# A change to a kernel

A Trainium2 kernel in Tile. Each change is traced through the code before it is run; then its result is given, and at the end why.

## The kernel

This version passes the check below. Parts that the changes do not touch are left out, as marked.

~~~python
import math
from contextlib import ExitStack
import concourse.bass as bass
import concourse.tile as tile
from concourse import mybir
from concourse.masks import make_identity
from concourse._compat import with_exitstack
F32 = mybir.dt.float32
AF = mybir.ActivationFunctionType
ALU = mybir.AluOpType
AX = mybir.AxisListType
PSUM = bass.MemoryType.PSUM
P = 128
EPS = 1e-5
@with_exitstack
def tile_perceiver_layer(
# ... lines 17 to 33 left out
    ln_gamma: bass.AP,
    ln_beta: bass.AP,
    router_wT: bass.AP,
    router_b: bass.AP,
    w1: bass.AP,
    b1: bass.AP,
    w2: bass.AP,
    b2: bass.AP,
    out: bass.AP,
):
    nc = tc.nc
    B, T, D = x.shape
    S = context.shape[1]
    NT = B * T
    NTT = NT // P
    ND = D // P
    H = 8
    HD = D // H
    E = b2.shape[0]
    NP1 = w1.shape[1]
    NP2 = w2.shape[1]
    SB = 512
    NSB = -(-S // SB)
    SCALE = 1.0 / math.sqrt(D / 16)
# ... lines 58 to 71 stand in the diff
        return t
    def load_rows(src, name, pool=const):
        t = pool.tile([P, src.shape[0]], F32, name=name)
        nc.scalar.dma_start(out=t, in_=src.partition_broadcast(P))
        return t
    bq_sb = load_cols(bq, "bq_sb")
    bk_sb = load_cols(bk, "bk_sb")
    bv_sb = load_cols(bv, "bv_sb")
    b1_sb = load_cols(b1, "b1_sb")
    attl_sb = load_rows(att_l, "attl_sb")
    attr_sb = load_rows(att_r, "attr_sb")
    rb_sb = load_rows(router_b, "rb_sb")
    b2_sb = const.tile([E, D], F32, name="b2_sb")
    nc.scalar.dma_start(out=b2_sb, in_=b2)
    rw_sb = const.tile([P, ND, E], F32, name="rw_sb")
    nc.scalar.dma_start(out=rw_sb, in_=router_wT)
    same = const.tile([P, P], F32, name="same")
    nc.gpsimd.memset(same, 0.0)
    for i in range(P // T):
        nc.gpsimd.memset(same[i * T : (i + 1) * T, i * T : (i + 1) * T], 1.0)
    stacked = const.tile([P, T], F32, name="stacked")
    nc.vector.tensor_tensor(stacked, ident[:, 0:T], ident[:, T : 2 * T], ALU.add)
    before = const.tile([P, E, E], F32, name="before")
    nc.gpsimd.memset(before, 0.0)
    for e in range(1, E):
        nc.gpsimd.memset(before[:, e, 0:e], 1.0)
    b1_rows = const.tile([P, b1.shape[1] // P, P], F32, name="b1_rows")
    tri = const.tile([P, P], F32, name="tri")
    nc.gpsimd.memset(tri, 1.0)
    nc.gpsimd.affine_select(
        out=tri, in_=tri, pattern=[[1, P]], compare_op=ALU.is_gt, fill=0.0, base=0,
        channel_multiplier=-1,
    )
    ones = const.tile([P, P], F32, name="ones")
    nc.gpsimd.memset(ones, 1.0)
    first = const.tile([P, E], F32, name="first")
    for e in range(E):
        nc.gpsimd.memset(first[:, e : e + 1], float(e * NT))
    masks = const.tile([P, NTT, E], F32, name="masks")
    place = const.tile([P, NTT, 2], mybir.dt.int32, name="place")
    weight = const.tile([P, NTT, 2], F32, name="weight")
    counts = const.tile([1, E], mybir.dt.int32, name="counts")
    dram = ctx.enter_context(tc.tile_pool(name="dram", bufs=1, space=bass.MemoryType.DRAM))
    sorted_x = dram.tile([E * NT, D], F32, name="sorted_x")
# ... lines 116 to 122 stand in the diff
        t = (early if n % (EARLY + LATE) < EARLY else late).tile([P, PAN], F32, tag="panel", name="panel")
        src = w1[e, i, :, 0, :] if i < NP1 else w2[e, i - NP1].rearrange("p c d -> p (c d)")
# ... lines 125 to 130 stand in the diff
        nc.vector.bn_stats(out=stats, in_=src)
# ... lines 132 to 478 stand in the diff
        cols = ffn.enter_context(tc.tile_pool(name="cols", bufs=2))
        gpool = ffn.enter_context(tc.tile_pool(name="gpool", bufs=2))
        tps = ffn.enter_context(tc.tile_pool(name="tps", bufs=2, space=PSUM))
        hps = ffn.enter_context(tc.tile_pool(name="hps", bufs=3, space=PSUM))
        ops = ffn.enter_context(tc.tile_pool(name="ops", bufs=2, space=PSUM))
        PC = PAN // (2 * ND * P)
        PW = PC * P
        NC1 = NP1 * PC
        NC2 = NC1 // NP2
        NB = NT // P
        engines = [mybir.EngineType.PE, mybir.EngineType.Activation, mybir.EngineType.DVE, mybir.EngineType.Pool]
        def load_rows_of(e, j):
            r = rows.tile([P, D], F32, tag="r", name="r")
            at = e * NT + j * P
            nc.gpsimd.dma_start(out=r, in_=sorted_x[at : at + P, :])
            return r
        def turn(r, tag):
            tr = tps.tile([P, ND, P], F32, tag="t", name="t")
            for k in range(ND):
                nc.tensor.transpose(tr[:, k, :], r[:, k * P : (k + 1) * P], ident)
            xT = cols.tile([P, ND, P], F32, tag=tag, name=tag, bufs=NB - 1 if tag == "xT" else 2)
            nc.vector.tensor_copy(xT, tr)
# ... lines 501 to 504 left out
        def dense(e, j, xT):
            r = load_rows_of(e, j + 1) if j + 1 < NB else None
            g = gpool.tile([P, NC1, P], F32, tag="g", name="g")
            for n in range(NC1):
# ... lines 509 to 512 left out
                for half in range(2):
                    for k in range(ND):
                        nc.tensor.matmul(
# ... lines 516 to 519 left out
                            stop=(k == ND - 1),
                        )
                col = e * 2 * NC1 + n
                nc.scalar.activation(
                    g[:, n, :], h[:, 0, :], AF.Silu, bias=b1_sb[:, col : col + 1]
                )
                nc.vector.scalar_tensor_tensor(
                    g[:, n, :],
                    h[:, 1, :],
                    b1_sb[:, col + NC1 : col + NC1 + 1],
                    g[:, n, :],
                    ALU.add,
                    ALU.mult,
                )
            ahead = turn(r, "xT") if j + 1 < NB else None
            o = ops.tile([P, D], F32, tag="o", name="o")
            for n in range(NC1):
# ... lines 537 to 543 stand in the diff
        def narrow(e, j, xT, s):
            G = P // s
            M = NP1 // G
            W = D // G
            gT = gpool.tile([P, M, PC, P], F32, tag="g", name="gT")
            for m in range(M):
                h = hps.tile([P, 2, PC, P], F32, tag="h", name="hn")
                for k in range(ND):
                    for q in range(G):
                        w = panels[e * NPAN + m * G + q].rearrange("p (k c) -> p k c", k=ND)
                        nc.tensor.matmul(
# ... lines 555 to 558 left out
                            stop=(k == ND - 1),
                        )
                    if k == 0:
                        for half in range(2):
                            for c in range(PC):
                                for q in range(G):
                                    at = e * 2 * NC1 + half * NC1 + (m * G + q) * PC + c
                                    nc.tensor.matmul(
                                        h[q * s : (q + 1) * s, half, c, :],
                                        ident[:, at % P : at % P + 1].to_broadcast([P, s]),
                                        b1_rows[:, at // P, :],
# ... lines 570 to 572 left out
                g = gpool.tile([P, PC, P], F32, tag="gn", name="gn")
                nc.scalar.activation(g, h[:, 0], AF.Silu)
                nc.vector.tensor_tensor(g, h[:, 1], g, ALU.mult)
                tr = tps.tile([P, PC, P], F32, tag="t", name="tn")
                for c in range(PC):
                    nc.tensor.transpose(tr[:, c, :], g[:, c, :], ident)
                nc.vector.tensor_copy(gT[:, m], tr)
            o = ops.tile([P, W], F32, tag="o", name="on")
            for n in range(NC1):
                p, c = divmod(n, PC)
                m, i = divmod(p, G)
                for q in range(G):
                    nc.tensor.matmul(
                        o[q * s : (q + 1) * s, :],
                        gT[:, m, c, i * s : (i + 1) * s],
                        w2_chunk(e, n)[:, q * W : (q + 1) * W],
# ... lines 589 to 595 stand in the diff
                nc.gpsimd.dma_start(
                    out=sorted_y[at : at + s, q * W : (q + 1) * W], in_=y[q * s : (q + 1) * s, :]
                )
        def arm(cond, label):
            return tc.If(cond, label=label, preferred_fallthrough_block=True)
        def foretell(cond, label):
            tc.mark_branch_hint_location(label, hint=cond, engines=[mybir.EngineType.PE])
        def level(e, j, xT):
            n = held[e]
            with arm(n <= j * P + 64, f"narrow_{e}_{j}"):
# ... lines 606 to 618 left out
        held = [
            nc.values_load(counts[0:1, e : e + 1], engines=engines, min_val=0, max_val=NT)
            for e in range(E)
        ]
        asked = EARLY
        firsts = [load_rows_of(e, 0) for e in range(2)]
        xT = turn(firsts[0], "x0")
        for e in range(E):
            while asked < min(E * NPAN, e * NPAN + EARLY + LATE):
                load_panel(asked)
                asked += 1
            if e + 2 < E:
                firsts.append(load_rows_of(e + 2, 0))
            xT_next = turn(firsts[e + 1], "x0") if e + 1 < E else None
            level(e, 0, xT)
            xT = xT_next
        for t in range(NTT):
            for c in range(2):
                y = rows.tile([P, D], F32, tag="r", name="back")
                nc.gpsimd.indirect_dma_start(
                    out=y,
                    out_offset=None,
                    in_=sorted_y,
# ... lines 642 to 650 stand in the diff
    def cols(b):
        return b.reshape(-1, P).T
    w1, w2 = a["L0_ffn_w1"], a["L0_ffn_w2"]
    E, H2, D = w1.shape
    hid = H2 // 2
    w1p = w1.reshape(E, 2, hid // 256, 256, D // P, P).transpose(0, 2, 5, 4, 1, 3)
    w1p = w1p.reshape(E, hid // 256, P, 1, -1)
    w2p = w2.reshape(E, D, hid // 512, 4, P).transpose(0, 2, 4, 3, 1)
    rw = a["L0_ffn_router_w"].T.reshape(D // P, P, E).transpose(1, 0, 2)
    laid = {
        "x": a["x"],
        "context": a["ctx_1024"],
        "wqT": a["L0_xattn_Wq"].T,
        "bq": cols(a["L0_xattn_bq"]),
        "wk": a["L0_xattn_Wk"],
        "bk": cols(a["L0_xattn_bk"]),
        "wvT": a["L0_xattn_Wv"].T,
        "bv": cols(a["L0_xattn_bv"]),
        "woT": a["L0_xattn_Wo"].T,
        "bo": a["L0_xattn_bo"],
        "wlT": a["L0_attn_Wl"].T,
        "wrT": a["L0_attn_Wr"].T,
# ... lines 673 to 685 left out
def kernel(**inputs):
# ... lines 687 to 692 left out
    for name, a in _layout(inputs).items():
        arrays[f"in_{name}_dram"] = a
        args.append(
            nc.dram_tensor(
# ... lines 697 to 699 left out
    shape = inputs["x"].shape
    args.append(nc.dram_tensor("out_0_dram", shape, F32, kind="ExternalOutput").ap())
# ... lines 702 to 705 left out
~~~

## The check

Each version is built for the chip and then run in the instruction-level simulator with its race detector on. The run must end, and the outputs must be finite and agree with the reference within bounds. A version can fail by a data race, a semaphore race, a deadlock, NaN or inf, wrong values, a read of memory that it has not written, or a refusal by the build. The simulator fills memory that was never written with NaN and refuses most reads of bytes that still belong to an earlier tile. Tile gives a tile its slot at its first write; tiles of one tag take their slots in the order in which the code first writes them, while other ready work may be reordered; a deadlock over slots is found when the kernel is built.

## Change 1, to the kernel above

~~~diff
--- before.py
+++ after.py
@@ -58,14 +58,14 @@
     xf = x.flatten_outer_dims()
     outf = out.flatten_outer_dims()
     const = ctx.enter_context(tc.tile_pool(name="const", bufs=1))
-    small = ctx.enter_context(tc.tile_pool(name="small", bufs=4))
-    work = ctx.enter_context(tc.tile_pool(name="work", bufs=2))
+    small = ctx.enter_context(tc.tile_pool(name="small", bufs=2))
     ident = const.tile([P, P], F32, name="ident")
     make_identity(nc, ident)
     eps = const.tile([P, 1], F32, name="eps")
     nc.vector.memset(eps, EPS)
-    xs = const.tile([P, NTT, D], F32, name="xs")
-    nc.sync.dma_start(out=xs, in_=xf.rearrange("(t p) d -> p t d", p=P))
+    xs = [const.tile([P, D], F32, name=f"xs{t}") for t in range(NTT)]
+    for t in range(NTT):
+        nc.sync.dma_start(out=xs[t], in_=xf[t * P : (t + 1) * P, :])
     def load_cols(src, name):
         t = const.tile([P, src.shape[1]], F32, name=name)
         nc.scalar.dma_start(out=t, in_=src)
@@ -116,7 +116,7 @@
     sorted_y = dram.tile([E * NT, D], F32, name="sorted_y")
     NPAN = NP1 + NP2
     PAN = w1.shape[4]
-    EARLY, LATE = 9, 8
+    EARLY, LATE = 11, 6
     panels = {}
     def load_panel(n):
         e, i = divmod(n, NPAN)
@@ -125,6 +125,9 @@
         nc.sync.dma_start(out=t, in_=src)
         panels[n] = t
     def layernorm(dst, src):
+        mean, rstd = moments(src)
+        nc.vector.tensor_scalar(dst, src, mean, rstd, ALU.subtract, ALU.mult)
+    def moments(src):
         stats = small.tile([P, 6], F32, tag="stats", name="stats")
         mv = small.tile([P, 2], F32, tag="mv", name="mv")
         rstd = small.tile([P, 1], F32, tag="rstd", name="rstd")
@@ -132,347 +135,375 @@
         nc.vector.bn_aggr(out=mv, in_=stats)
         nc.scalar.activation(rstd, mv[:, 1:2], AF.Sqrt, bias=eps)
         nc.vector.reciprocal(rstd, rstd)
-        nc.vector.tensor_scalar(dst, src, mv[:, 0:1], rstd, ALU.subtract, ALU.mult)
+        return mv[:, 0:1], rstd
     with ExitStack() as attn:
         wide_const = attn.enter_context(tc.tile_pool(name="wide_const", bufs=1))
-        hT = wide_const.tile([P, ND, NT], F32, name="hT")
-        xr = wide_const.tile([P, NTT, D], F32, name="xr")
+        wpool = attn.enter_context(tc.tile_pool(name="wpool", bufs=5))
+        tok = attn.enter_context(tc.tile_pool(name="tok", bufs=2))
+        wide = attn.enter_context(tc.tile_pool(name="wide", bufs=1))
+        ps = attn.enter_context(tc.tile_pool(name="ps", bufs=3, space=PSUM))
+        cross = ExitStack()
+        cpool = cross.enter_context(tc.tile_pool(name="cpool", bufs=8, side="right"))
+        tpool = cross.enter_context(tc.tile_pool(name="tpool", bufs=2, side="right"))
+        def load_weight(src):
+            t = wpool.tile([P, ND, D], F32, tag="w", name="w")
+            nc.sync.dma_start(out=t, in_=src.rearrange("(k p) e -> p k e", p=P))
+            return t
+        wq_sb = load_weight(wqT)
+        wk_sb = load_weight(wk)
         bo_sb = load_rows(bo, "bo_sb", wide_const)
         gamma_sb = load_rows(ln_gamma, "gamma_sb", wide_const)
         beta_sb = load_rows(ln_beta, "beta_sb", wide_const)
-        wpool = attn.enter_context(tc.tile_pool(name="wpool", bufs=3))
-        ps = attn.enter_context(tc.tile_pool(name="ps", bufs=2, space=PSUM))
-        def load_weight(src, eng):
-            t = wpool.tile([P, ND, D], F32, tag="w", name="w")
-            eng.dma_start(out=t, in_=src.rearrange("(k p) e -> p k e", p=P))
-            return t
-        def transpose_tile(dst, src, t):
+        def turned(src, tag, pool=tok):
             tr = ps.tile([P, ND, P], F32, tag="tr", name="tr")
             for k in range(ND):
                 nc.tensor.transpose(tr[:, k, :], src[:, k * P : (k + 1) * P], ident)
-            nc.vector.tensor_copy(dst[:, :, t * P : (t + 1) * P], tr)
-        def project_T(dst, w, src, bias):
+            dst = pool.tile([P, ND, P], F32, tag=tag, name=tag)
+            nc.vector.tensor_copy(dst, tr)
+            return dst
+        def project_T(w, src):
+            mm = ps.tile([P, ND, P], F32, tag="mm", name="mm")
             for m in range(ND):
-                mm = ps.tile([P, NT], F32, tag="mm", name="mm", bufs=3)
                 for k in range(ND):
                     nc.tensor.matmul(
-                        mm,
+                        mm[:, m, :],
                         w[:, k, m * P : (m + 1) * P],
                         src[:, k, :],
                         start=(k == 0),
                         stop=(k == ND - 1),
                     )
-                if bias is None:
-                    nc.vector.tensor_copy(dst[:, m, :], mm)
-                else:
-                    nc.scalar.activation(
-                        dst[:, m, :], mm, AF.Identity, bias=bias[:, m : m + 1]
-                    )
-        def project(w, src, t):
-            mm = ps.tile([P, D], F32, tag="mm", name="mm", bufs=3)
+            return mm
+        def project(w, src):
+            mm = ps.tile([P, D], F32, tag="mm", name="mm")
             for k in range(ND):
                 nc.tensor.matmul(
-                    mm,
-                    src[:, k, t * P : (t + 1) * P],
-                    w[:, k, :],
-                    start=(k == 0),
-                    stop=(k == ND - 1),
+                    mm, src[:, k, :], w[:, k, :], start=(k == 0), stop=(k == ND - 1)
                 )
             return mm
-        with ExitStack() as cross:
-            cpool = cross.enter_context(tc.tile_pool(name="cpool", bufs=7))
-            tpool = cross.enter_context(tc.tile_pool(name="tpool", bufs=2))
-            one = cross.enter_context(tc.tile_pool(name="one", bufs=1))
-            for i in range(b1.shape[1] // P):
-                tr = ps.tile([P, P], F32, tag="tr", name="tr")
-                nc.tensor.transpose(tr, b1_sb[:, i * P : (i + 1) * P], ident)
-                nc.vector.tensor_copy(b1_rows[:, i, :], tr)
-            wq_sb = load_weight(wqT, nc.sync)
-            wk_sb = load_weight(wk, nc.sync)
-            wv_sb = load_weight(wvT, nc.gpsimd)
-            wo_sb = load_weight(woT, nc.gpsimd)
-            for t in range(NTT):
-                xn = work.tile([P, D], F32, tag="xn", name="xn")
-                layernorm(xn, xs[:, t, :])
-                transpose_tile(hT, xn, t)
-            qT = one.tile([P, ND, NT], F32, tag="qT", name="qT")
-            project_T(qT, wq_sb, hT, bq_sb)
-            qkT = one.tile([P, ND, NT], F32, tag="qkT", name="qkT")
-            project_T(qkT, wk_sb, qT, None)
-            qb = one.tile([P, NTT], F32, tag="qb", name="qb")
-            qb_ps = ps.tile([P, NTT], F32, tag="sc", name="qb_ps")
-            for t in range(NTT):
+        def add_bias(dst, mm, bias):
+            for m in range(ND):
+                nc.scalar.activation(dst[:, m, :], mm[:, m, :], AF.Identity, bias=bias[:, m : m + 1])
+        qks, qbs = [], []
+        def queries(t):
+            xn = tok.tile([P, D], F32, tag="xr", name="xn")
+            layernorm(xn, xs[t])
+            hT = turned(xn, "hT")
+            qT = tok.tile([P, ND, P], F32, tag="vT", name="qT", bufs=1)
+            add_bias(qT, project_T(wq_sb, hT), bq_sb)
+            qk = tok.tile([P, ND, P], F32, tag="qk", name="qk", bufs=NTT)
+            nc.vector.tensor_copy(qk, project_T(wk_sb, qT))
+            qb_ps = ps.tile([P, 1], F32, tag="sc", name="qb_ps", bufs=2)
+            for k in range(ND):
+                nc.tensor.matmul(
+                    qb_ps, qT[:, k, :], bk_sb[:, k : k + 1], start=(k == 0), stop=(k == ND - 1)
+                )
+            qb = small.tile([P, 1], F32, tag="qb", name="qb", bufs=NTT)
+            nc.vector.tensor_scalar(qb, qb_ps, SCALE, None, ALU.mult)
+            qks.append(qk)
+            qbs.append(qb)
+        cs, scs, mxs, waiting, issued = {}, {}, {}, [], []
+        def in_line(ins):
+            if issued:
+                tc.add_manual_dep(
+                    ins.ins,
+                    issued[-1].ins.name,
+                    mybir.DependencyInfo(
+                        mybir.DependencyClass.NoSync, mybir.DependencyReason.DATA
+                    ),
+                    reason="order of the cross-attention",
+                )
+            issued.append(ins)
+        def load_context(t, j):
+            n = min(SB, S - j * SB)
+            for i in range(2):
+                src = context[2 * t + i, j * SB : j * SB + n, :]
+                if n == SB:
+                    c = cpool.tile([P, SB // P, D], F32, tag="c", name="c")
+                    nc.sync.dma_start(out=c, in_=src.rearrange("(c p) d -> p c d", p=P))
+                else:
+                    assert n <= P
+                    c = cpool.tile([P, 1, D], F32, tag="cl", name="cl", bufs=3)
+                    nc.sync.dma_start(out=c[:n, 0, :], in_=src)
+                cs[t, j, i] = c
+        def scores(t, j):
+            n = min(SB, S - j * SB)
+            if j == 0:
+                scs[t] = tpool.tile([P, S], F32, tag="sc", name="sc", bufs=2)
+                mxs[t] = small.tile([P, NSB], F32, tag="mx", name="mx")
+            sc_ps = ps.tile([P, SB], F32, tag="sc", name="sc_ps", bufs=2)
+            def product(k, cT):
+                for i in range(2):
+                    in_line(
+                        nc.tensor.matmul(
+                            sc_ps[i * T : (i + 1) * T, :n],
+                            qks[t][:, k, i * T : (i + 1) * T],
+                            cT[i],
+                            start=(k == 0),
+                            stop=(k == ND - 1),
+                        )
+                    )
+                if k == ND - 1:
+                    blk = scs[t][:, j * SB : j * SB + n]
+                    nc.scalar.activation(blk, sc_ps[:, :n], AF.Identity, bias=qbs[t], scale=SCALE)
+                    nc.vector.tensor_reduce(mxs[t][:, j : j + 1], blk, AX.X, ALU.max)
+            def copy(i, dst, tr):
+                if i:
+                    nc.scalar.copy(dst, tr)
+                else:
+                    nc.vector.tensor_copy(dst, tr)
+            if n == SB:
                 for k in range(ND):
-                    nc.tensor.matmul(
-                        qb_ps[:, t : t + 1],
-                        qT[:, k, t * P : (t + 1) * P],
-                        bk_sb[:, k : k + 1],
-                        start=(k == 0),
-                        stop=(k == ND - 1),
-                    )
-            nc.vector.tensor_scalar(qb, qb_ps, SCALE, None, ALU.mult)
-            for t in range(NTT):
-                cs = {}
-                for j in range(NSB):
+                    cT = tpool.tile([P, 2, SB], F32, tag="cT", name="cT", bufs=4)
+                    for i in range(2):
+                        tr = ps.tile([P, SB], F32, tag="tr", name="tr")
+                        for c in range(SB // P):
+                            in_line(
+                                nc.tensor.transpose(
+                                    tr[:, c * P : (c + 1) * P],
+                                    cs[t, j, i][:, c, k * P : (k + 1) * P],
+                                    ident,
+                                )
+                            )
+                        copy(i, cT[:, i, :], tr)
+                    if waiting:
+                        waiting.pop(0)()
+                    waiting.append(lambda k=k, cT=cT: product(k, [cT[:, 0, :], cT[:, 1, :]]))
+            else:
+                cT = tpool.tile([P, 2, ND, n], F32, tag="cT", name="cT", bufs=4)
+                for i in range(2):
+                    tr = ps.tile([P, ND, n], F32, tag="tr", name="tr")
+                    for k in range(ND):
+                        in_line(
+                            nc.tensor.transpose(
+                                tr[:, k, :], cs[t, j, i][:n, 0, k * P : (k + 1) * P], ident[:n, :n]
+                            )
+                        )
+                    copy(i, cT[:, i], tr)
+                if waiting:
+                    waiting.pop(0)()
+                for k in range(ND):
+                    waiting.append(lambda k=k: product(k, [cT[:, 0, k, :], cT[:, 1, k, :]]))
+        def all_waiting():
+            while waiting:
+                waiting.pop(0)()
+        def average(t):
+            nmax = small.tile([P, 1], F32, tag="nmax", name="nmax")
+            nc.vector.tensor_reduce(nmax, mxs[t], AX.X, ALU.max, negate=True)
+            ssum = small.tile([P, 1], F32, tag="ssum", name="ssum")
+            nc.scalar.activation(scs[t], scs[t], AF.Exp, bias=nmax, accum_out=ssum)
+            rsum = small.tile([P, 1], F32, tag="rsum", name="rsum")
+            nc.vector.reciprocal(rsum, ssum)
+            av = ps.tile([P, D], F32, tag="mm", name="av")
+            pTs = {}
+            for j in range(NSB + 1):
+                if j < NSB:
                     n = min(SB, S - j * SB)
-                    for i in range(2):
-                        src = context[2 * t + i, j * SB : j * SB + n, :]
-                        if n == SB:
-                            c = cpool.tile([P, SB // P, D], F32, tag="c", name="c")
-                            nc.sync.dma_start(
-                                out=c, in_=src.rearrange("(c p) d -> p c d", p=P)
-                            )
-                        else:
-                            assert n <= P
-                            c = cpool.tile([P, 1, D], F32, tag="cl", name="cl", bufs=3)
-                            nc.sync.dma_start(out=c[:n, 0, :], in_=src)
-                        cs[j, i] = c
-                sc = one.tile([P, S], F32, tag="sc", name="sc")
-                mx = small.tile([P, NSB], F32, tag="mx", name="mx")
-                for j in range(NSB):
-                    n = min(SB, S - j * SB)
-                    cT = []
-                    for i in range(2):
-                        ct = tpool.tile([P, ND, SB], F32, tag="cT", name="cT")
-                        for k in range(ND):
-                            tr = ps.tile([P, SB], F32, tag="tr", name="tr")
-                            for c in range(-(-n // P)):
-                                w = min(P, n - c * P)
-                                nc.tensor.transpose(
-                                    tr[:, c * P : c * P + w],
-                                    cs[j, i][:w, c, k * P : (k + 1) * P],
-                                    ident[:w, :w],
-                                )
-                            if k % 2:
-                                nc.scalar.copy(ct[:, k, :n], tr[:, :n])
-                            else:
-                                nc.vector.tensor_copy(ct[:, k, :n], tr[:, :n])
-                        cT.append(ct)
-                    sc_ps = ps.tile([P, SB], F32, tag="sc", name="sc_ps")
-                    for k in range(ND):
-                        for i in range(2):
-                            r = t * P + i * T
-                            nc.tensor.matmul(
-                                sc_ps[i * T : (i + 1) * T, :n],
-                                qkT[:, k, r : r + T],
-                                cT[i][:, k, :n],
-                                start=(k == 0),
-                                stop=(k == ND - 1),
-                            )
-                    blk = sc[:, j * SB : j * SB + n]
-                    nc.scalar.activation(
-                        blk, sc_ps[:, :n], AF.Identity, bias=qb[:, t : t + 1], scale=SCALE
-                    )
-                    nc.vector.tensor_reduce(mx[:, j : j + 1], blk, AX.X, ALU.max)
-                nmax = small.tile([P, 1], F32, tag="nmax", name="nmax")
-                nc.vector.tensor_reduce(nmax, mx, AX.X, ALU.max, negate=True)
-                ssum = small.tile([P, 1], F32, tag="ssum", name="ssum")
-                nc.scalar.activation(sc, sc, AF.Exp, bias=nmax, accum_out=ssum)
-                rsum = small.tile([P, 1], F32, tag="rsum", name="rsum")
-                nc.vector.reciprocal(rsum, ssum)
-                av = ps.tile([P, D], F32, tag="mm", name="av", bufs=3)
-                for j in range(NSB):
-                    n = min(SB, S - j * SB)
+                    w = min(P, n)
                     nch = -(-n // P)
                     tr = ps.tile([P, SB // P, P], F32, tag="tr", name="tr")
                     for c in range(nch):
-                        w = min(P, n - c * P)
                         s0 = j * SB + c * P
-                        nc.tensor.transpose(tr[:w, c, :], sc[:, s0 : s0 + w], ident)
+                        in_line(nc.tensor.transpose(tr[:w, c, :], scs[t][:, s0 : s0 + w], ident))
                     pT = tpool.tile([P, SB // P, P], F32, tag="pT", name="pT")
-                    w = min(P, n)
                     nc.vector.tensor_copy(pT[:w, :nch, :], tr[:w, :nch, :])
+                    pTs[j] = pT, w, nch
+                if j > 0:
+                    pT, w, nch = pTs[j - 1]
                     for c in range(nch):
                         for i in range(2):
-                            nc.tensor.matmul(
-                                av[i * T : (i + 1) * T, :],
-                                pT[:w, c, i * T : (i + 1) * T],
-                                cs[j, i][:w, c, :],
-                                start=(j == 0 and c == 0),
-                                stop=(j == NSB - 1 and c == nch - 1),
+                            in_line(
+                                nc.tensor.matmul(
+                                    av[i * T : (i + 1) * T, :],
+                                    pT[:w, c, i * T : (i + 1) * T],
+                                    cs[t, j - 1, i][:w, c, :],
+                                    start=(j == 1 and c == 0),
+                                    stop=(j == NSB and c == nch - 1),
+                                )
                             )
-                avg = work.tile([P, D], F32, tag="xn", name="avg")
-                nc.vector.tensor_scalar(avg, av, rsum, None, ALU.mult)
-                transpose_tile(hT, avg, t)
-                if t < 2:
-                    zeros = one.tile([P, D], F32, tag="zeros", name="zeros")
-                    nc.gpsimd.tensor_scalar(zeros, avg, 0.0, 0.0, ALU.is_equal, ALU.mult)
-                    for e in range(E):
-                        nc.gpsimd.dma_start(
-                            out=(sorted_x, sorted_y)[t][e * NT : (e + 1) * NT, :].rearrange(
-                                "(j p) d -> p j d", p=P
-                            ),
-                            in_=zeros.unsqueeze(1).to_broadcast([P, NTT, D]),
-                        )
-            vT = one.tile([P, ND, NT], F32, tag="qT", name="vT")
-            project_T(vT, wv_sb, hT, bv_sb)
-            for t in range(NTT):
-                mm = project(wo_sb, vT, t)
-                nc.gpsimd.tensor_tensor(xs[:, t, :], xs[:, t, :], bo_sb, ALU.add)
-                nc.vector.tensor_tensor(xs[:, t, :], mm, xs[:, t, :], ALU.add)
-        early = ctx.enter_context(tc.tile_pool(name="early", bufs=EARLY, side="right"))
-        with ExitStack() as selfa:
-            one = selfa.enter_context(tc.tile_pool(name="selfone", bufs=1))
-            wide = selfa.enter_context(tc.tile_pool(name="wide", bufs=2))
-            probs = [one.tile([P, H, P], F32, tag=f"probs{i}", name=f"probs{i}") for i in range(2)]
-            for pr in probs:
-                nc.gpsimd.memset(pr, 0.0)
-            wl_sb = load_weight(wlT, nc.gpsimd)
-            wr_sb = load_weight(wrT, nc.gpsimd)
-            wf_sb = load_weight(wfT, nc.gpsimd)
-            for n in range(EARLY):
-                load_panel(n)
-            hs = one.tile([P, NTT, D], F32, tag="hs", name="hs")
-            scattered = []
-            for t in range(NTT):
-                layernorm(hs[:, t, :], xs[:, t, :])
-                transpose_tile(hT, hs[:, t, :], t)
-            def half_score(dst, f, att):
-                lk = wide.tile([P, H, HD], F32, tag="lk", name="lk")
-                nc.vector.scalar_tensor_tensor(lk, f, 0.01, f, ALU.mult, ALU.max)
+            avg = tok.tile([P, D], F32, tag="avg", name="avg", bufs=1)
+            nc.vector.tensor_scalar(avg, av, rsum, None, ALU.mult)
+            return avg
+        def mix(t, avg):
+            vT = tok.tile([P, ND, P], F32, tag="vT", name="vT", bufs=1)
+            add_bias(vT, project_T(wv_sb, turned(avg, "hT")), bv_sb)
+            nc.gpsimd.tensor_tensor(xs[t], xs[t], bo_sb, ALU.add)
+            nc.vector.tensor_tensor(xs[t], project(wo_sb, vT), xs[t], ALU.add)
+        probs = [wide_const.tile([P, H, P], F32, name=f"probs{i}") for i in range(1)]
+        for pr in probs:
+            nc.gpsimd.memset(pr, 0.0)
+        def half_score(dst, f, att):
+            lk = wide.tile([P, H, HD], F32, tag="lk", name="lk", bufs=2)
+            nc.vector.scalar_tensor_tensor(lk, f, 0.01, f, ALU.mult, ALU.max)
+            nc.vector.tensor_tensor(lk, lk, att.unsqueeze(1).to_broadcast([P, H, HD]), ALU.mult)
+            nc.vector.tensor_reduce(dst, lk, AX.X, ALU.add)
+        def per_head(a):
+            return a.unsqueeze(2).to_broadcast([a.shape[0], H, T])
+        def attend(t):
+            hs = wide.tile([P, D], F32, tag="hs", name="hs")
+            layernorm(hs, xs[t])
+            hT = turned(hs, "hT")
+            fr = wide.tile([P, H, HD], F32, tag="fr", name="fr")
+            fl = wide.tile([P, H, HD], F32, tag="fl", name="fl")
+            nc.scalar.copy(fr.rearrange("p h d -> p (h d)"), project(wr_sb, hT))
+            nc.scalar.copy(fl.rearrange("p h d -> p (h d)"), project(wl_sb, hT))
+            sl = small.tile([P, H], F32, tag="sl", name="sl")
+            sr = small.tile([P, H], F32, tag="sr", name="sr")
+            half_score(sr, fr, attr_sb)
+            dg = wide.tile([P, H, T], F32, tag="lk", name="dg", bufs=2)
+            nc.vector.tensor_tensor(
+                dg, stacked.unsqueeze(1).to_broadcast([P, H, T]), per_head(sr), ALU.mult
+            )
+            srb = ps.tile([P, H, T], F32, tag="sc", name="srb", bufs=2)
+            nc.tensor.matmul(srb, same, dg, start=True, stop=True)
+            half_score(sl, fl, attl_sb)
+            score = wide.tile([P, H, T], F32, tag="fl", name="score")
+            nc.vector.tensor_tensor(score, srb, per_head(sl), ALU.add)
+            mx = small.tile([P, H], F32, tag="mxh", name="mxh")
+            nc.vector.tensor_reduce(mx, score, AX.X, ALU.max)
+            nc.vector.tensor_tensor(score, score, per_head(mx), ALU.subtract)
+            nc.scalar.activation(score, score, AF.Exp)
+            ssum = small.tile([P, H], F32, tag="sumh", name="sumh")
+            nc.vector.tensor_reduce(ssum, score, AX.X, ALU.add)
+            nc.vector.reciprocal(ssum, ssum)
+            pr = probs[0]
+            for i in range(P // T):
+                r = slice(i * T, (i + 1) * T)
                 nc.vector.tensor_tensor(
-                    lk, lk, att.unsqueeze(1).to_broadcast([P, H, HD]), ALU.mult
-                )
-                nc.vector.tensor_reduce(dst, lk, AX.X, ALU.add)
-            def per_head(a):
-                return a.unsqueeze(2).to_broadcast([a.shape[0], H, T])
-            for t in range(NTT):
-                fl = wide.tile([P, H, HD], F32, tag="fl", name="fl")
-                fr = wide.tile([P, H, HD], F32, tag="fr", name="fr")
-                nc.scalar.copy(fl.rearrange("p h d -> p (h d)"), project(wl_sb, hT, t))
-                nc.scalar.copy(fr.rearrange("p h d -> p (h d)"), project(wr_sb, hT, t))
-                sl = small.tile([P, H], F32, tag="sl", name="sl")
-                sr = small.tile([P, H], F32, tag="sr", name="sr")
-                half_score(sl, fl, attl_sb)
-                half_score(sr, fr, attr_sb)
-                dg = wide.tile([P, H, T], F32, tag="dg", name="dg")
-                nc.vector.tensor_tensor(
-                    dg,
-                    stacked.unsqueeze(1).to_broadcast([P, H, T]),
-                    per_head(sr),
-                    ALU.mult,
-                )
-                srb = ps.tile([P, H, T], F32, tag="sc", name="srb")
-                nc.tensor.matmul(srb, same, dg, start=True, stop=True)
-                score = wide.tile([P, H, T], F32, tag="score", name="score")
-                nc.vector.tensor_tensor(score, srb, per_head(sl), ALU.add)
-                mx = small.tile([P, H], F32, tag="mxh", name="mxh")
-                nc.vector.tensor_reduce(mx, score, AX.X, ALU.max)
-                nc.vector.tensor_tensor(score, score, per_head(mx), ALU.subtract)
-                nc.scalar.activation(score, score, AF.Exp)
-                ssum = small.tile([P, H], F32, tag="sumh", name="sumh")
-                nc.vector.tensor_reduce(ssum, score, AX.X, ALU.add)
-                nc.vector.reciprocal(ssum, ssum)
-                pr = probs[t % 2]
-                for i in range(P // T):
-                    r = slice(i * T, (i + 1) * T)
-                    nc.vector.tensor_tensor(
-                        pr[r, :, i * T : (i + 1) * T],
-                        score[r],
-                        per_head(ssum[r, :]),
-                        ALU.mult,
-                    )
-                prT = wide.tile([P, H, P], F32, tag="prT", name="prT")
-                for g in range(2):
-                    tr = ps.tile([P, H // 2, P], F32, tag="tr", name="tr")
-                    for c in range(H // 2):
-                        nc.tensor.transpose(tr[:, c, :], pr[:, g * (H // 2) + c, :], ident)
-                    nc.scalar.copy(prT[:, g * (H // 2) : (g + 1) * (H // 2), :], tr)
-                sa_ps = ps.tile([P, ND, P], F32, tag="mm", name="sa_ps", bufs=3)
-                for h in range(H):
-                    r = (h % 2) * HD
-                    nc.tensor.matmul(
-                        sa_ps[r : r + HD, h // 2, :],
-                        fr[:, h, :],
-                        prT[:, h, :],
-                        start=True,
-                        stop=True,
-                    )
-                saT = wide.tile([P, ND, P], F32, tag="saT", name="saT")
-                nc.scalar.copy(saT, sa_ps)
-                y = wide.tile([P, D], F32, tag="y", name="y")
-                nc.vector.tensor_tensor(y, project(wf_sb, saT, 0), hs[:, t, :], ALU.add)
-                layernorm(y, y)
-                nc.gpsimd.tensor_tensor(y, y, gamma_sb, ALU.mult)
-                nc.gpsimd.tensor_tensor(y, y, beta_sb, ALU.add)
-                nc.vector.tensor_tensor(xs[:, t, :], xs[:, t, :], y, ALU.add)
-                xn = xr[:, t, :]
-                layernorm(xn, xs[:, t, :])
-                tr = ps.tile([P, ND, P], F32, tag="tr", name="tr")
-                for k in range(ND):
-                    nc.tensor.transpose(tr[:, k, :], xn[:, k * P : (k + 1) * P], ident)
-                rT = wide.tile([P, ND, P], F32, tag="rT", name="rT")
-                nc.vector.tensor_copy(rT, tr)
-                lg_ps = ps.tile([P, E], F32, tag="sc", name="lg_ps")
-                for k in range(ND):
-                    nc.tensor.matmul(
-                        lg_ps, rT[:, k, :], rw_sb[:, k, :], start=(k == 0), stop=(k == ND - 1)
-                    )
-                lg = small.tile([P, E], F32, tag="lg", name="lg")
-                nc.vector.tensor_tensor(lg, lg_ps, rb_sb, ALU.add)
-                full = [P, E, E]
-                above = small.tile(full, F32, tag="above", name="above")
-                equal = small.tile(full, F32, tag="equal", name="equal")
-                other = lg.unsqueeze(1).to_broadcast(full)
-                mine = lg.unsqueeze(2).to_broadcast(full)
-                nc.vector.tensor_tensor(above, other, mine, ALU.is_gt)
-                nc.vector.tensor_tensor(equal, other, mine, ALU.is_equal)
-                nc.vector.tensor_tensor(equal, equal, before, ALU.mult)
-                nc.vector.tensor_tensor(above, above, equal, ALU.add)
-                rank = small.tile([P, E], F32, tag="rank", name="rank")
-                nc.vector.tensor_reduce(rank, above, AX.X, ALU.add)
-                nc.vector.tensor_scalar(masks[:, t, :], rank, 1.5, None, ALU.is_lt)
-                pos = ps.tile([P, E], F32, tag="sc", name="pos")
-                for u in range(t + 1):
-                    nc.tensor.matmul(
-                        pos, tri if u == t else ones, masks[:, u, :], start=(u == 0), stop=(u == t)
-                    )
-                picks = small.tile([P, 2, E], F32, tag="picks", name="picks")
-                nc.vector.tensor_scalar(picks[:, 0, :], rank, 0.5, None, ALU.is_lt)
-                nc.vector.tensor_scalar(picks[:, 1, :], rank, 1.0, None, ALU.is_equal)
-                top = small.tile([P, 1], F32, tag="top", name="top")
-                nc.vector.tensor_reduce(top, lg, AX.X, ALU.max, negate=True)
-                told = small.tile([P, 2, E], F32, tag="told", name="told")
-                nc.scalar.activation(told[:, 1, :], lg, AF.Exp, bias=top)
-                nc.vector.tensor_tensor(told[:, 1, :], told[:, 1, :], masks[:, t, :], ALU.mult)
-                norm = small.tile([P, 1], F32, tag="norm", name="norm")
-                nc.vector.tensor_reduce(norm, told[:, 1, :], AX.X, ALU.add)
-                nc.vector.reciprocal(norm, norm)
-                nc.vector.tensor_scalar(told[:, 1, :], told[:, 1, :], norm, None, ALU.mult)
-                nc.vector.tensor_tensor(told[:, 0, :], pos, first, ALU.add)
-                both = small.tile([P, 2, 2, E], F32, tag="both", name="both")
-                nc.vector.tensor_tensor(
-                    both,
-                    picks.unsqueeze(2).to_broadcast([P, 2, 2, E]),
-                    told.unsqueeze(1).to_broadcast([P, 2, 2, E]),
-                    ALU.mult,
-                )
-                found = small.tile([P, 2, 2], F32, tag="found", name="found")
-                nc.vector.tensor_reduce(found, both, AX.X, ALU.add)
-                nc.vector.tensor_copy(place[:, t, :], found[:, :, 0])
-                nc.vector.tensor_copy(weight[:, t, :], found[:, :, 1])
-                for c in range(2):
-                    scattered.append(
-                        nc.gpsimd.indirect_dma_start(
-                            out=sorted_x,
-                            out_offset=bass.IndirectOffsetOnAxis(ap=place[:, t, c : c + 1], axis=0),
-                            in_=xn,
-                            in_offset=None,
-                        )
-                    )
-                tg = ps.tile([E, P], F32, tag="tr", name="tg")
-                nc.tensor.transpose(tg, told[:, 1, :], ident)
-                gT = small.tile([E, P], F32, tag="gT", name="gT")
-                nc.scalar.copy(gT, tg)
-                mm = ps.tile([P, D], F32, tag="mm", name="mm", bufs=3)
-                nc.tensor.matmul(mm, gT, b2_sb, start=True, stop=True)
-                nc.vector.tensor_tensor(xs[:, t, :], mm, xs[:, t, :], ALU.add)
-            cnt = ps.tile([1, E], F32, tag="sc", name="cnt")
-            for t in range(NTT):
+                    pr[r, :, i * T : (i + 1) * T], score[r], per_head(ssum[r, :]), ALU.mult
+                )
+            prT = wide.tile([P, H, P], F32, tag="prT", name="prT")
+            for g in range(2):
+                tr = ps.tile([P, H // 2, P], F32, tag="tr", name="tr")
+                for c in range(H // 2):
+                    nc.tensor.transpose(tr[:, c, :], pr[:, g * (H // 2) + c, :], ident)
+                nc.scalar.copy(prT[:, g * (H // 2) : (g + 1) * (H // 2), :], tr)
+            sa_ps = ps.tile([P, ND, P], F32, tag="mm", name="sa_ps")
+            for h in range(H):
+                r = (h % 2) * HD
                 nc.tensor.matmul(
-                    cnt, ones[:, 0:1], masks[:, t, :], start=(t == 0), stop=(t == NTT - 1)
-                )
-            nc.vector.tensor_copy(counts, cnt)
+                    sa_ps[r : r + HD, h // 2, :], fr[:, h, :], prT[:, h, :], start=True, stop=True
+                )
+            saT = tok.tile([P, ND, P], F32, tag="vT", name="saT", bufs=1)
+            nc.scalar.copy(saT, sa_ps)
+            nc.gpsimd.tensor_tensor(xs[t], xs[t], beta_sb, ALU.add)
+            y = wide.tile([P, D], F32, tag="y", name="y")
+            nc.vector.tensor_tensor(y, project(wf_sb, saT), hs, ALU.add)
+            mean, rstd = moments(y)
+            nc.vector.scalar_tensor_tensor(y, y, mean, gamma_sb, ALU.subtract, ALU.mult)
+            nc.vector.scalar_tensor_tensor(xs[t], y, rstd, xs[t], ALU.mult, ALU.add)
+        def route(t):
+            xn = tok.tile([P, D], F32, tag="xr", name="xr")
+            layernorm(xn, xs[t])
+            rT = turned(xn, "hT")
+            lg_ps = ps.tile([P, E], F32, tag="sc", name="lg_ps", bufs=2)
+            for k in range(ND):
+                nc.tensor.matmul(
+                    lg_ps, rT[:, k, :], rw_sb[:, k, :], start=(k == 0), stop=(k == ND - 1)
+                )
+            lg = small.tile([P, E], F32, tag="lg", name="lg")
+            nc.vector.tensor_tensor(lg, lg_ps, rb_sb, ALU.add)
+            full = [P, E, E]
+            above = small.tile(full, F32, tag="above", name="above", bufs=2)
+            equal = small.tile(full, F32, tag="equal", name="equal", bufs=2)
+            other = lg.unsqueeze(1).to_broadcast(full)
+            mine = lg.unsqueeze(2).to_broadcast(full)
+            nc.vector.tensor_tensor(above, other, mine, ALU.is_gt)
+            nc.vector.tensor_tensor(equal, other, mine, ALU.is_equal)
+            nc.vector.tensor_tensor(equal, equal, before, ALU.mult)
+            nc.vector.tensor_tensor(above, above, equal, ALU.add)
+            rank = small.tile([P, E], F32, tag="rank", name="rank")
+            nc.vector.tensor_reduce(rank, above, AX.X, ALU.add)
+            nc.vector.tensor_scalar(masks[:, t, :], rank, 1.5, None, ALU.is_lt)
+            pos = ps.tile([P, E], F32, tag="sc", name="pos", bufs=2)
+            for u in range(t + 1):
+                nc.tensor.matmul(
+                    pos, tri if u == t else ones, masks[:, u, :], start=(u == 0), stop=(u == t)
+                )
+            picks = small.tile([P, 2, E], F32, tag="picks", name="picks")
+            nc.vector.tensor_scalar(picks[:, 0, :], rank, 0.5, None, ALU.is_lt)
+            nc.vector.tensor_scalar(picks[:, 1, :], rank, 1.0, None, ALU.is_equal)
+            top = small.tile([P, 1], F32, tag="top", name="top")
+            nc.vector.tensor_reduce(top, lg, AX.X, ALU.max, negate=True)
+            told = small.tile([P, 2, E], F32, tag="told", name="told")
+            nc.scalar.activation(told[:, 1, :], lg, AF.Exp, bias=top)
+            nc.vector.tensor_tensor(told[:, 1, :], told[:, 1, :], masks[:, t, :], ALU.mult)
+            norm = small.tile([P, 1], F32, tag="norm", name="norm")
+            nc.vector.tensor_reduce(norm, told[:, 1, :], AX.X, ALU.add)
+            nc.vector.reciprocal(norm, norm)
+            nc.vector.tensor_scalar(told[:, 1, :], told[:, 1, :], norm, None, ALU.mult)
+            nc.vector.tensor_tensor(told[:, 0, :], pos, first, ALU.add)
+            both = small.tile([P, 2, 2, E], F32, tag="both", name="both", bufs=2)
+            nc.vector.tensor_tensor(
+                both,
+                picks.unsqueeze(2).to_broadcast([P, 2, 2, E]),
+                told.unsqueeze(1).to_broadcast([P, 2, 2, E]),
+                ALU.mult,
+            )
+            found = small.tile([P, 2, 2], F32, tag="found", name="found")
+            nc.vector.tensor_reduce(found, both, AX.X, ALU.add)
+            nc.vector.tensor_copy(place[:, t, :], found[:, :, 0])
+            nc.vector.tensor_copy(weight[:, t, :], found[:, :, 1])
+            for c in range(2):
+                nc.gpsimd.indirect_dma_start(
+                    out=sorted_x,
+                    out_offset=bass.IndirectOffsetOnAxis(ap=place[:, t, c : c + 1], axis=0),
+                    in_=xn,
+                    in_offset=None,
+                )
+            tg = ps.tile([E, P], F32, tag="tr", name="tg")
+            nc.tensor.transpose(tg, told[:, 1, :], ident)
+            gT = small.tile([E, P], F32, tag="gT", name="gT", bufs=2)
+            nc.scalar.copy(gT, tg)
+            mm = ps.tile([P, D], F32, tag="mm", name="mm")
+            nc.tensor.matmul(mm, gT, b2_sb, start=True, stop=True)
+            nc.vector.tensor_tensor(xs[t], mm, xs[t], ALU.add)
+        for t in range(NTT):
+            queries(t)
+        for j in range(NSB):
+            load_context(0, j)
+        wv_sb = load_weight(wvT)
+        wo_sb = load_weight(woT)
+        wr_sb = load_weight(wrT)
+        for j in range(NSB):
+            scores(0, j)
+        wl_sb = load_weight(wlT)
+        wf_sb = load_weight(wfT)
+        zeros = wide.tile([P, D], F32, tag="y", name="zeros")
+        nc.gpsimd.memset(zeros, 0.0)
+        for e in range(E):
+            nc.gpsimd.dma_start(
+                out=sorted_x[e * NT : (e + 1) * NT, :].rearrange("(j p) d -> p j d", p=P),
+                in_=zeros.unsqueeze(1).to_broadcast([P, NTT, D]),
+            )
+        for i in range(b1.shape[1] // P):
+            tr = ps.tile([P, P], F32, tag="tr", name="tr")
+            nc.tensor.transpose(tr, b1_sb[:, i * P : (i + 1) * P], ident)
+            nc.vector.tensor_copy(b1_rows[:, i, :], tr)
+        for t in range(NTT):
+            if t + 1 < NTT:
+                for j in range(NSB):
+                    load_context(t + 1, j)
+                scores(t + 1, 0)
+            else:
+                all_waiting()
+            avg = average(t)
+            if t + 1 == NTT:
+                cross.close()
+                early = ctx.enter_context(tc.tile_pool(name="early", bufs=EARLY, side="right"))
+                for n in range(EARLY):
+                    load_panel(n)
+            mix(t, avg)
+            attend(t)
+            route(t)
+            if t + 1 < NTT:
+                for j in range(1, NSB):
+                    scores(t + 1, j)
+        cnt = ps.tile([1, E], F32, tag="sc", name="cnt", bufs=2)
+        for t in range(NTT):
+            nc.tensor.matmul(
+                cnt, ones[:, 0:1], masks[:, t, :], start=(t == 0), stop=(t == NTT - 1)
+            )
+        nc.vector.tensor_copy(counts, cnt)
     with ExitStack() as ffn:
         late = ffn.enter_context(tc.tile_pool(name="late", bufs=LATE))
         rows = ffn.enter_context(tc.tile_pool(name="rows", bufs=6))
@@ -537,7 +568,7 @@
                 nc.tensor.matmul(
                     o, g[:, n, :], w2_chunk(e, n), start=(n == 0), stop=(n == NC1 - 1)
                 )
-            y = work.tile([P, D], F32, tag="y", name="y")
+            y = gpool.tile([P, D], F32, tag="y", name="y")
             nc.scalar.copy(y, o)
             nc.gpsimd.dma_start(out=sorted_y[e * NT + j * P : e * NT + (j + 1) * P, :], in_=y)
             return ahead
@@ -589,7 +620,7 @@
                         start=(n == 0),
                         stop=(n == NC1 - 1),
                     )
-            y = work.tile([P, W], F32, tag="y", name="yn")
+            y = gpool.tile([P, W], F32, tag="y", name="yn")
             nc.scalar.copy(y, o)
             at = e * NT + j * P
             for q in range(G):
@@ -642,9 +673,9 @@
                     in_offset=bass.IndirectOffsetOnAxis(ap=place[:, t, c : c + 1], axis=0),
                 )
                 nc.vector.scalar_tensor_tensor(
-                    xs[:, t, :], y, weight[:, t, c : c + 1], xs[:, t, :], ALU.mult, ALU.add
-                )
-            nc.sync.dma_start(out=outf[t * P : (t + 1) * P, :], in_=xs[:, t, :])
+                    xs[t], y, weight[:, t, c : c + 1], xs[t], ALU.mult, ALU.add
+                )
+            nc.sync.dma_start(out=outf[t * P : (t + 1) * P, :], in_=xs[t])
 def _layout(v):
     import numpy as np
     a = {k: np.asarray(x) for k, x in v.items()}
~~~

### Trace

1. The hunks in diff order.
   - `work` goes, `small` gets 2 buffers, and `xs` becomes NTT separate tiles loaded on sync.
   - `EARLY, LATE` go from 9, 8 to 11, 6. `layernorm` is split into `moments` plus a scalar op.
   - The attention block becomes per-tile functions. `wpool` has 5, `cpool` tag `c` 8, `cl` 3, `cT` 4, `sc` (SBUF) 2 and `pT` 2. PSUM tags are `tr` 3, `mm` 3 and `sc` 2. A list `waiting` delays products, and `in_line` chains PE instructions.
   - Zeroing of `sorted_y` is removed, and `sorted_x` is zeroed from a memset tile.
   - FFN `y` moves to `gpool`, and the final sums use `xs[t]`.

2. PSUM: `tr` 3 + `mm` 3 + `sc` 2 = 8 slots. Each tile is at most 512 fp32, one bank. The Trainium skill's PSUM page gives 8 banks of 2 KiB, so this fits exactly.

3. Weights: wq, wk, wv, wo, wr take five slots. `wl_sb` needs wq's slot and `wf_sb` needs wk's. Both are last read in `queries`, which is traced before those loads. No cycle arises here.

4. Is `sorted_y` read unwritten? The gather uses `place[:, t, c]`, the same row numbers used by the scatter. Each is an expert base plus a position below that expert's count. The printed `narrow` and `dense` write rows by those bases. Part of `level` is left out. Nothing printed shows a gathered row outside the written ones.

5. `zeros` shares tag `y` in `wide` with one slot. The first `attend` y waits for the zeroing DMAs to release it. The scatter into `sorted_x` follows those DMAs through the tracked DRAM tile. That closes.

6. Shapes for the cross-attention. `sa_ps[r : r + HD, h // 2, :]` with H = 8 reaches index 3, and a `[P, ND, P]` tile fits one bank only with ND at most 4, so ND = 4, D = 512, HD = 64. The old `mm` of `[P, NT]` in one bank gives NT at most 512, so NTT at most 4. The old `if t < 2:` with `(sorted_x, sorted_y)[t]` is a guard that only matters for NTT above 2. The remainder branch, with its own tag `cl` and `assert n <= P`, only matters when S is not a multiple of 512. S and B are not printed; the case taken is some full blocks plus one short block, with NTT of 3 or 4.

7. The context slots. In `load_context(t + 1, j)`, are the tiles for `scores(t + 1, 0)` available before `average(t)` releases tile t's? With two full blocks, tile t holds 4 `c` slots and tile t+1 takes the other 4. With three, 6 are held and 2 remain, which is just what j = 0 needs. The third `cl` slot also exists, and the fourth waits for `average(t)`. No cycle.

8. `waiting` for t = 0. A full block pops one before each append, so it keeps the list length, except that the first block starts empty and leaves 1. The short block pops 1 and appends 4: length 4, all sharing one `cT`, named N. In loop trip 0, `scores(1, 0)` pops those four and leaves its own four. All of tile 0's products precede `average(0)`. The suspicion that tile 0's scores are incomplete closes.

9. `cT` slots in that trip: N, f0, f1, f2 fill four slots. f3's copy needs N released. PE order by `in_line` is the two f3 transposes, then N's last product. The transposes take two of three `tr` slots and the product needs no new `cT`. N is released and the copy runs. No deadlock at this point.

10. End of trip 0: `scores(1, j)` for j from 1. Each full block exchanges four for four, each new copy waiting for one product issued just behind its two transposes. The short block then starts with four entries a0 to a3. It transposes into two `tr` slots, pops a0, gets that `cT` slot as M, and appends m0 to m3. The list is a1, a2, a3, m0, m1, m2, m3: length 7, with four `cT` slots occupied by a1, a2, a3, M.

11. Trip 1, `scores(2, 0)`. g0 waits for a1, g1 for a2, g2 for a3; each pop supplies the release. g3 finds M, g0, g1, g2 occupying all four slots. Its iteration pops only m0. M still has m1, m2 and m3 as readers, so neither copy of g3 can run, and its two `tr` tiles stay held.

12. Then `all_waiting()` is not called because `t + 1 < NTT`. `average(1)` reads `mxs[1]` and `scs[1]`, although the final activation and reduction for the short block sit in m3's product. In trace order those bytes have no writer yet. This is a fault of its own: an unwritten mx column and score block.

13. Can scheduling go on despite g3? `average(1)`, `mix`, `attend` and `route` use one `tr` tile at a time, so the third slot carries them. Next comes `scores(2, 1)`, a full block or the short one. Its first transpose group, i = 0, takes the third `tr` slot. Its copy needs a `cT` slot behind g3 in tag order, and none is free. Group i = 1 needs a fourth `tr` tile, and there are 3.

14. Could m1 to m3 overtake and free M? `in_line` adds a dependency from each product to the previously traced PE instruction. m1 is popped only after both groups of transposes, so it depends on the blocked i = 1 group. The cycle is: m1 after the i = 1 transposes, which need a `tr` slot held by g3; g3's copies need M's `cT` slot; M's release needs m1 to m3. Reordering other ready work cannot break it.

15. Remaining places. FFN `y` in `gpool` with 2 slots is written by scalar and read by DMA, and tracked. `scalar_tensor_tensor(y, y, mean, gamma_sb, ...)` followed by rstd equals the former normalisation times gamma, with beta added earlier. `early` opens after `cross.close()` on the last trip, where `all_waiting()` has already run.

16. Weighing: with a short block and at least three token tiles, the slot cycle of step 14 holds on every schedule and appears when the kernel is built. The unwritten read of step 12 would only be seen in a run, which the build does not reach. If S were a multiple of 512, or NTT were 2, both would vanish, and the riskiest new access would be `average`'s read of `mxs[t]`, closed by the pops in `scores(t + 1, 0)` or by `all_waiting()`. The forecast is a slot deadlock.

Verdict before the run: it deadlocks (chance of passing: 21 in 100).

### Result

The version deadlocked.

~~~text
DeadlockException: Deadlock detected!
Tile cT_1215 (needed by I-1221, InstTensorCopy from kernel.py::253) is waiting for a slot of tag 'cT' (without tag= or offset=, a tile's tag is its name) of pool 'tpool' (bufs=4); all of that tag's slots are held by cT_1134, cT_1168, cT_1183, cT_1198.
Tile c_1635 (needed by I-1636, InstDMACopy from kernel.py::222) is waiting for a slot of tag 'c' (without tag= or offset=, a tile's tag is its name) of pool 'cpool' (bufs=8); all of that tag's slots are held by c_1149, c_1151, c_1153, c_1155, c_1157, c_1159, c_1631, c_1633.
Tile cl_1645 (needed by I-1646, InstDMACopy from kernel.py::226) is waiting for a slot of tag 'cl' (without tag= or offset=, a tile's tag is its name) of pool 'cpool' (bufs=3); all of that tag's slots are held by cl_1161, cl_1163, cl_1643.
Tile tr_1497 (needed by I-1498, InstMatmult from kernel.py::261) is waiting for a slot of tag 'tr' (without tag= or offset=, a tile's tag is its name) of pool 'ps' (bufs=3); all of that tag's slots are held by tr_1216, tr_1222, tr_1491.
If the tiles on a line above must be live at the same time, raise bufs= for their tag or give some of them another tag.
  line 733, in kernel: with _tile.TileContext(nc) as tc:
~~~

## Trying a fix

Steps 10 to 14 found this. `cT_1215` is g3, I-1221 its first copy; `cT_1134` is M, and 1168, 1183, 1198 are g0 to g2; `tr_1497` is the refused fourth `tr`. The short block must empty `waiting` before adding four, curing step 12 too.

~~~diff
--- before.py
+++ after.py
@@ -280,6 +280,5 @@
                         )
                     copy(i, cT[:, i], tr)
-                if waiting:
-                    waiting.pop(0)()
+                all_waiting()
                 for k in range(ND):
                     waiting.append(lambda k=k: product(k, [cT[:, 0, k, :], cT[:, 1, k, :]]))
~~~

The short block now always leaves exactly its own four products, so every trip repeats trip 0: the next four-step block pops all four, frees their shared `cT` before its last copies, and completes `mxs[t]` before `average(t)`. The drained products follow only two transpose groups, within three `tr` slots, and need no new `cT`. The remaining risk is a fault later in the run, such as the no longer zeroed `sorted_y` or the panels over closed pools; passing is likely. Chance of passing: 83 in 100.

The patched version passed the check.

The pass confirms that draining the list before the short block's appends removes the slot cycle and puts tile 1's last score products before `average(1)`; the patched version was not run on a chip. It cures the fault. Given up is some of the products' delay into the next tile's transposes. The forecast's "every trip repeats trip 0" is false for the last trip, which takes `else: all_waiting()`.

## Why change 1 failed

The rule is shown by the message and the code: a slot is freed only after its last reader, so a reader must not be ordered behind an instruction that waits for that slot, directly or through the slots of other tiles. Here m1 stands behind transposes that wait for a `tr` slot, and g3's copies, which would free one, wait for M's `cT` slot. Before the change each block's products were issued right after its own copies, with no list and no `in_line`, so nothing carried over.

On a chip. The build stops while the instructions are being ordered, so no program exists and nothing reaches a chip.

The trace in hindsight. Steps 10 to 14 decided it, and they hold. The result settles the shapes that step 6 had to assume: three full blocks and one short block, and, since `c_1149` to `c_1159` are tile 2's context and `c_1631` onward belong to the load of one more tile, NTT of 4 by step 6's bound. Step 12's second fault, `average(1)` tracing its reads before the last product's writes, was never run; the patched version lacks it, since the four entries left by a short block are popped in `scores(t + 1, 0)` or `all_waiting()`. Step 4 rested on the left-out part of `level`; the patched version passed without zeroing `sorted_y`, which bears the step out for the drawn inputs.

To carry over. When a change delays work through a list, count pushes and pops per block over several outer trips, the odd-sized block included. For each tile that delayed work reads, check that no reader is ordered behind an instruction that waits, directly or through another tile, for its slot; where entries share a tile, the last of them decides.
